# A change to a kernel

A Trainium2 kernel in raw Bass. Each change is traced through the code before it is run; then its result is given, and at the end why.

## The inputs

From the reference program:

~~~python
kernel_name = 'mk_gnn_resnorm_d2_gnn_r16_7bcd58'
~~~

The reference program's inputs, by name, type and shape:

~~~text
x: float32 [3125, 512]
src: int32 [53125]
dst: int32 [53125]
edge_attr_20: float32 [53125, 20]
edge_attr_4: float32 [53125, 4]
edge_weight: float32 [53125]
L0_gnn_Ws_self: float32 [3, 512, 512]
L0_gnn_Ws_neigh: float32 [3, 512, 512]
L0_gnn_bs: float32 [3, 512]
L1_gnn_w_in2f_s: float32 [128, 32]
L1_gnn_w_in2f_v: float32 [128, 32]
L1_gnn_W1: float32 [20, 32]
L1_gnn_b1: float32 [32]
L1_gnn_W2: float32 [32, 192]
L1_gnn_b2: float32 [192]
L1_gnn_w_f2o1_s: float32 [64, 128]
L1_gnn_w_f2o1_v: float32 [64, 128]
L1_gnn_w_f2o2_s: float32 [128, 128]
L1_gnn_w_f2o2_v: float32 [128, 128]
~~~

## The kernel

This version passes the check below. Parts that the changes do not touch are left out, as marked.

~~~python
import concourse.bass as bass
from concourse import mybir
F32 = mybir.dt.float32
F16 = mybir.dt.float16
BF16 = mybir.dt.bfloat16
I32 = mybir.dt.int32
ALU = mybir.AluOpType
ACT = mybir.ActivationFunctionType
AX = mybir.AxisListType
P = 128
N, E, D = 3125, 53125, 512
TILES = 25
TN = N // TILES
# ... lines 14 to 26 left out
CH = -(-E // P)
# ... lines 28 to 33 left out
EP = 125
EC = E // EP
NODES = 5
BLOCKS = TN // NODES
GB = N // NODES // EP
CODES = TILES * NODES
RUN = P + 1
PER_BANK = 4
PARTS = -(-BLOCKS // PER_BANK)
LAG = 6
CHUNK = NODES * TN
A_ROW = TILES * TN + 11
class Chain:
    def __init__(self, engine, sem, base=0):
        self.engine, self.sem, self.base, self.k = engine, sem, base, 0
    def link(self, ins):
        self.k += 1
        ins.then_inc(self.sem, 1)
        self.engine.wait_ge(self.sem, self.base + self.k)
class Region:
    def __init__(self, flat, size):
        self.flat, self.size, self.at = flat, size, 0
    def take(self, rows, shape, dt=F32, at=None):
        n = 1
        for k in shape:
            n *= k
        size = mybir.dt.size(dt)
        start = self.at if at is None else at
        end = start + n * size
        assert end <= self.size, (end, self.size)
        if at is None:
            self.at = -(-end // 32) * 32
        part = self.flat[0:rows, start // 2:end // 2]
        if dt != F16:
            part = part.bitcast(dt)
        names = "abc"[:len(shape)]
        return part.rearrange(f"p ({' '.join(names)}) -> p {' '.join(names)}", **dict(zip(names, shape)))
def gnn_kernel(nc, x, src, dst, src_n, pay, ws, wn, bs, w_in, w1, b1, w2, b2, wf1, wf2, out):
    def sb(name, shape, dt=F32):
        return nc.alloc_sbuf_tensor(name, shape, dt)
# ... lines 74 to 79 left out
    degrees = nc.dram_tensor("degrees", [N], F32).ap()
    msg_table = nc.dram_tensor("msg_table", [N, G], F32).ap()
    by_src = nc.dram_tensor("by_src", [(TILES + EXTRAS + 1) * WIN, PAY], F32).ap()
    extra = nc.dram_tensor("extra", [N, 2 * G], F32).ap()
    early_rows = nc.dram_tensor("early_rows", [TILES * P, GS * G], F32).ap()
    second_rows = nc.dram_tensor("second_rows", [P, GS * G], F32).ap()
    ident = sb("ident", [P, P])
    node_iota = sb("node_iota", [P, TN], BF16)
    node_iota32 = sb("node_iota32", [P, TN])
    tile_lo = sb("tile_lo", [P, BINS + 1])
    chunk_lo = sb("chunk_lo", [P, NODES])
    thr = sb("thr", [P, GB])
    ones32 = sb("ones32", [P, P])
    tri32 = sb("tri32", [P, P])
    bias = sb("bias", [P, LAYERS, D])
    wbuf = sb("wbuf", [P, 2, 2 * KC * D * 2], F16)
    weights = [wbuf[:, b, :].bitcast(F32).rearrange("p (a k n) -> p a k n", a=2, k=KC) for b in range(2)]
    tbuf = [sb(f"table{b}", [P, TILES * 2 * D], F16) for b in range(2)]
# ... lines 98 to 100 left out
    abuf = sb("abuf", [P, 3 * A_ROW], F16)
    a_wide = [abuf[:, b * A_ROW:b * A_ROW + TILES * TN].bitcast(BF16) for b in range(3)]
    a_tile = [a[0:TN, :].rearrange("p (a d) -> p a d", a=TILES) for a in a_wide]
# ... lines 104 to 109 stand in the diff
    h_t = [sb(f"h_t{b}", [P, KC, TN]) for b in range(2)]
    row_max = sb("row_max", [P, 1])
    row_pow = sb("row_pow", [P, 1], I32)
    row_inv_i = sb("row_inv_i", [P, 1], I32)
# ... lines 114 to 118 left out
    flags = sb("flags", [P, 4])
    rounds_i = sb("rounds_i", [1, 2], I32)
    sort_sb = sb("sort", [P, 7 * CH * 2], F16)
    sort = Region(sort_sb[:, :], 7 * CH * 4)
    src_i = sort.take(P, [CH], I32)
    bin_f = sort.take(P, [CH])
    rel_f = sort.take(P, [CH])
    in_bin = sort.take(P, [CH])
# ... lines 127 to 132 stand in the diff
    e_second = early.take(P, [GS], I32)
    e_f = early.take(P, [2, TILES, HALF])
    e_fs = early.take(P, [GS])
# ... lines 136 to 138 left out
    e_need = early.take(1, [3], I32)
# ... lines 140 to 151 left out
    extra_tile = sb("extra_tile", [1, EXTRAS], I32)
    extras_i = sb("extras_i", [1, 2], I32)
# ... lines 154 to 161 left out
    T_SIZE = TILES * 2 * D * 2
    low = Region(tbuf[1][:, :], 5 * 4 * D)
    runs = low.take(EP, [GB, EC], I32, at=0)
    part_d = low.take(EP, [GB, RUN], F32, at=0)
    part_q = low.take(EP, [GB, P], I32, at=2592)
    part_r = low.take(EP, [GB, P], F32, at=5184)
    wide_iota = low.take(P, [CHUNK], F32, at=0)
    count_f = low.take(TN, [NODES, TN], F32, at=2528)
    count_i = low.take(TN, [CHUNK], I32, at=5056)
    count_d = low.take(TN, [CHUNK], I32, at=7584)
    high = Region(tbuf[1][:, :], T_SIZE)
    high.at = 5 * 4 * D
    oh_b = [high.take(P, [BLOCKS, TN], BF16) for _ in range(2)]
# ... lines 175 to 189 stand in the diff
    g_cut = alias.take(P, [CH])
    g_b = alias.take(P, [CH])
    g_a = alias.take(P, [CH])
    g_tmp = alias.take(P, [CH])
    g_q = alias.take(P, [CH], I32)
    g_deg = alias.take(TN, [TN])
    g_part = alias.take(TN, [TN])
    g_ohb = alias.take(P, [TN], BF16)
    g_ohw = alias.take(P, [CHUNK], BF16)
    g_zero = alias.take(P, [D], BF16)
    g_spare_sb = sb("g_spare", [P, 1])
    g_spare = g_spare_sb[:, :]
    assert alias.at <= 5 * 4 * D + 4 * 6272
    pre = Region(abuf[:, :], 3 * A_ROW * 2)
    iota_i = pre.take(P, [CHUNK], I32)
    iota_s = pre.take(P, [256], I32)
    dst_i = pre.take(EP, [EC + 1], I32)
    dst_f = pre.take(EP, [EC + 1])
    diag = pre.take(EP, [EP])
    below = pre.take(EP, [GB, EP], BF16)
    dst_r = pre.take(EP, [GB, RUN], I32)
    src_r = pre.take(EP, [GB, P], I32)
# ... lines 212 to 217 stand in the diff
    f_state = [low.take(TN, [D], F32, at=6272), Region(tbuf[0][:, :], T_SIZE).take(TN, [D], F32, at=6272)]
    wreg = Region(wbuf[:, :, :].rearrange("p a k -> p (a k)"), 2 * 2 * KC * D * 4)
    m_relu = wreg.take(P, [NBLK, P])
# ... lines 221 to 225 left out
    treg = Region(tbuf[0][:, :], T_SIZE)
# ... lines 227 to 233 left out
    areg = Region(abuf[:, :], 3 * A_ROW * 2)
# ... lines 235 to 239 left out
    o_y = areg.take(P, [D])
# ... lines 241 to 250 left out
    p_agg = p_low
# ... lines 252 to 254 left out
    p_b = [p_top[:, 0:D], p_top[:, D:2 * D]]
# ... lines 256 to 280 left out
    s_ctp = [sem("codes_transposed0"), sem("codes_transposed1")]
    s_cols = sem("columns_ready")
    s_degn = sem("node_degrees_ready")
    s_degst = sem("degrees_stored")
    s_degld = sem("degrees_loaded")
    s_degt = sem("degrees_transposed")
    s_meta = sem("rounds_ready")
    s_ohb = sem("one_hot_b_ready")
    s_ohc = sem("one_hot_c_ready")
# ... lines 290 to 328 left out
    s_fc = sem("far_step")
# ... lines 330 to 388 left out
    RS_B = 1.0 / float(B) ** 0.5
    RS_M = 1.0 / float(2 * F) ** 0.5
# ... lines 391 to 396 stand in the diff
        return range(2 * p, min(2 * p + 2, TILES))
    def early_step(p, half):
# ... lines 399 to 407 left out
    def node_rows(t):
        return slice(t * TN, min(t * TN + P, N)), slice(0, min(P, N - t * TN))
# ... lines 410 to 413 left out
    def builder_of(w):
        return w - LAG if 0 <= w - LAG < TILES else None
# ... lines 416 to 453 left out
    with nc.Block() as block:
        @block.sync
        def _(sp):
            for s in (s_gst, s_fs, s_xfill, s_xs):
                sp.sem_inc(s, 1)
            def load_x(i):
                if i >= 2:
                    sp.wait_ge(s_tp, i - 1)
                rows, parts = node_rows(i)
                sp.dma_start(st_in[i % 2][parts, :], x[rows, :]).then_inc(s_x[i % 2], 16)
# ... lines 464 to 468 left out
            def store_adj(tb):
                sp.wait_ge(s_blke, PARTS * (tb + 1))
                sp.dma_start(adj[tb, :, :], bt_wide[tb % 2]).then_inc(s_bts[tb % 2], 16)
# ... lines 472 to 486 left out
            def load_adj(k, plane):
# ... lines 488 to 491 left out
                sp.dma_start(a_wide[k % 3],
                             adj[bass.ds(plane + k % TILES, 1), :, :].rearrange("a p k -> (a p) k")).then_inc(s_a[k % 3], 16)
# ... lines 494 to 498 left out
            def blank_extra_window(q):
                e = nc.s_assert_within(q * WIN + (TILES - 1) * WIN, TILES * WIN, (TILES + EXTRAS - 1) * WIN,
                                       skip_runtime_bounds_check_because="there are at most EXTRAS further windows")
                sp.dma_start(by_src[bass.ds(e, WIN), :].rearrange("(p j) k -> p j k", j=SLOTS), blank[:, :, :]).then_inc(s_xfill, 16)
# ... lines 503 to 509 left out
            def general_planes(q):
                sp.wait_ge(s_cols, 4)
                sp.dma_start(g_dst[:, :], dst[0:P * CH].rearrange("(p c) -> p c", p=P)).then_inc(s_gl, 16)
                sp.wait_ge(s_gdone, q)
                for plane in range(2):
                    sp.dma_start(adj[bass.ds(q + ((plane + 1) * TILES - 1), 1), :, :].rearrange("a p k -> (a p) k"),
                                 bt_wide[plane]).then_inc(s_gst, 16)
                wait_alone(sp, s_gst, q * 32 + 1)
            def far_planes(ps):
                def body(q):
                    n = q + ps * TILES
                    for i in (0, 1):
                        sp.wait_ge(s_sto[i], loads_of(ps * TILES + TILES - 1 - (ps + i) % 2))
                    if ps:
                        sp.wait_ge(s_acc, ps * TILES)
                    sp.dma_start(f_adj[ps % 2].rearrange("p a d -> p (a d)"),
                                 adj[bass.ds(q + (2 * TILES - 1), 1), 0:TN, :].rearrange("a p k -> (a p) k")).then_inc(s_fl, 16)
                    rows = states[bass.ds((n - 1) * P, TN), :]
                    sp.dma_start(f_state[ps % 2], rows).then_inc(s_fl, 16)
                    wait_alone(sp, s_fd, n)
                    sp.dma_start(rows, f_state[ps % 2]).then_inc(s_fs, 16)
                    wait_alone(sp, s_fs, n * 16 + 1)
                general(sp, body)
            blank_sums, blank_rows = (a.rearrange("n k -> (n k)").rearrange("(s p c) -> s p c", s=TILES, p=P) for a in (extra, msg_table))
            sp.dma_start(dst_i[:, :], bass.AP(dst.tensor, 0, [[EC, EP], [1, EC + 1]])).then_inc(s_dst, 16)
# ... lines 535 to 542 stand in the diff
            later = biases[1:] + consts + blocks
            for w in range(TILES):
                if w + 2 < TILES:
                    load_x(w + 2)
# ... lines 547 to 553 left out
                    blank_window(w - 12)
                if 8 <= w < 20:
                    if w == 8:
# ... lines 557 to 565 stand in the diff
                    sp.wait_ge(s_meta, 1)
                    general(sp, general_planes)
                    plane = sp.value_load(rounds_i[0:1, 1:2], min_val=1, max_val=TILES + 1) - 1
                if builder_of(w - 1) is not None:
# ... lines 570 to 572 left out
            for k in range(AGGS):
                ps = k // TILES
                if builder_of(TILES + k - 1) is not None:
                    store_adj(builder_of(TILES + k - 1))
                if first_tile(k):
                    store_state(k + TILES - 1)
                    far_planes(ps)
                    load_state(k)
                    if ps == 2:
# ... lines 582 to 591 left out
                if 8 <= k < 8 + TILES:
                    t = k - 8
                    sp.dma_start(blank_sums[t, :, :], zeros[:, 0:2 * N * G // (P * TILES)]).then_inc(s_zero, 16)
                    sp.dma_start(blank_rows[t, :, :], zeros[:, 0:N * G // (P * TILES)]).then_inc(s_zero, 16)
# ... lines 596 to 621 left out
            def extra_round(q):
# ... lines 623 to 627 left out
                sp.dma_start(x_win, by_src[bass.ds(e, WIN), :].rearrange("(p j) k -> p j k", j=SLOTS)).then_inc(s_xl, 16)
# ... lines 629 to 664 left out
        def _(pool):
            pool.iota(iota_i[:, :], [[1, CHUNK]], base=0, channel_multiplier=0).then_inc(s_iota, 1)
            pool.iota(iota_s[:, 0:BINS + 1], [[TN, BINS + 1]], base=0, channel_multiplier=0).then_inc(s_iota, 1)
            pool.iota(iota_s[:, 32:32 + GB], [[NODES * EP, GB]], base=0, channel_multiplier=NODES).then_inc(s_iota, 1)
            pool.memset(ident[:, :], 0.0).then_inc(s_iota, 1)
# ... lines 670 to 672 left out
            pool.memset(ones32[:, :], 1.0).then_inc(s_iota, 1)
            pool.iota(iota_s[:, 40:40 + NODES], [[CHUNK, NODES]], base=0, channel_multiplier=0).then_inc(s_iota, 1)
# ... lines 675 to 684 left out
            def gather_runs(to, of, idx, g, done):
                pool.indirect_dma_start(
                    out=to[:, g, :], out_offset=None, in_=of.rearrange("(e a) -> e a", a=1),
                    in_offset=bass.IndirectOffsetOnAxis(ap=idx[:, g:g + 1], axis=0)).then_inc(done, 16)
# ... lines 689 to 703 left out
            for k in range(PIECES):
                pool.wait_ge(s_pay[k % 2], loads_of(k))
                angles = scat_row[:, k % 2, :, PAY_Y:PAY_Y + YD]
                pool.tensor_tensor(angles, angles, scat_row[:, k % 2, :, PAY_C:PAY_C + 1].broadcast_to([P, PIECE, YD]), ALU.mult).then_inc(s_prep, 1)
                pool.tensor_copy(scat_row[:, k % 2, :, PAY_SRC], rel_f[:, k * PIECE:(k + 1) * PIECE]).then_inc(s_prep, 1)
# ... lines 709 to 717 left out
            def gather(rows, win, j, done):
                pool.indirect_dma_start(
                    out=rows[:, j, :], out_offset=None, in_=msg_table[:, :],
                    in_offset=bass.IndirectOffsetOnAxis(ap=win[:, j, PAY_DST:PAY_DST + 1].bitcast(I32), axis=0)).then_inc(done, 16)
# ... lines 722 to 737 left out
            for t in range(TILES):
# ... lines 739 to 743 left out
                pool.tensor_copy(e_idx[:, t, :], win_p[t % 3][:, 0:GS, PAY_DST].bitcast(I32)).then_inc(s_eidx, 1)
            def gather_slot(s, j, idx):
                pool.indirect_dma_start(
                    out=e_rows[s % 3][:, j, :], out_offset=None, in_=msg_table[:, :],
                    in_offset=bass.IndirectOffsetOnAxis(ap=idx, axis=0)).then_inc(s_eg[s % 3], 16)
# ... lines 749 to 802 left out
        def _(pe):
# ... lines 804 to 816 left out
            def transpose_keep(i):
# ... lines 818 to 821 left out
                for k in range(4):
                    cols = rows[:, 0:B] if k == 0 else rows[:, B:4 * B].rearrange("p (b c) -> p c b", c=C3)[:, k - 1, :]
                    last = pe.transpose(p_t[:, k * P:k * P + TN], cols, ident[0:TN, 0:TN])
                last.then_inc(s_tp, 1)
            def product(i, a, between=None):
                l = i // TILES
                if a == 0:
                    pe.wait_ge(s_ht, i + 1)
                    if i % TILES == 0 and l:
                        pe.wait_ge(s_w[l], 32)
                    if i >= 2:
                        pe.wait_ge(s_row, i - 1)
                else:
                    if i == 0:
                        pe.wait_ge(s_w[0], 16)
                    pe.wait_ge(s_own, i)
                to = p_n[i % 2] if a == 0 else p_s
                for k in range(KC):
                    if i == 0 and a == 0:
                        pe.wait_ge(s_w0[k], 16)
                    last = pe.matmul(to[0:TN, :], h_t[i % 2][:, k, :], weights[l % 2][:, a, k, :], start=k == 0, stop=k == KC - 1)
                    if k == KC - 1:
                        last.then_inc(s_pn if a == 0 else s_ps, 1)
                    if between:
                        between(a * KC + k)
            def message_product(i):
# ... lines 848 to 854 left out
                for k in range(4):
                    last = pe.matmul(p_n[i % 2][0:TN, k * F:(k + 1) * F], h_t[i % 2][:, k, :], w_in_sb[:, min(k, 1), :], start=True, stop=True)
# ... lines 857 to 862 stand in the diff
                if n >= 2:
                    pe.wait_ge(s_blke, n - 1)
                first = j * PER_BANK
                count = min(PER_BANK, BLOCKS - first)
# ... lines 867 to 882 stand in the diff
                    n = q * NODES + c - (NODES - 1)
                    wait_alone(pe, s_gev, n)
                    for b, (lo, hi) in enumerate(((0, 500), (500, CHUNK))):
                        pe.matmul(p_b[b][0:TN, 0:hi - lo], g_zero[:, 0:TN], g_zero[:, 0:hi - lo], start=True, stop=False)
                    with pe.Fori(0, CH) as s:
                        m = n * CH + s - (CH - 1)
                        wait_alone(pe, s_goh, m)
                        pe.matmul(p_b[0][0:TN, 0:500], g_ohb, g_ohw[:, 0:500], start=False, stop=False)
                        pe.matmul(p_b[1][0:TN, 0:CHUNK - 500], g_ohb, g_ohw[:, 500:CHUNK], start=False, stop=False).then_inc(s_gused, 1)
                    for b, (lo, hi) in enumerate(((0, 500), (500, CHUNK))):
                        last = pe.matmul(p_b[b][0:TN, 0:hi - lo], g_zero[:, 0:TN], g_zero[:, 0:hi - lo], start=False, stop=True)
                    last.then_inc(s_gacc, 1)
                wait_alone(pe, s_gdeg, q)
                pe.matmul(p_b[0][0:TN, 0:1], g_deg, ones32[0:TN, 0:1], start=True, stop=True).then_inc(s_gdp, 1)
            def far_sums(ps):
                def body(q):
                    n = q + ps * TILES
                    pe.wait_ge(s_own, (ps + 1) * TILES)
                    wait_alone(pe, s_fa, n)
                    for a in range(TILES):
                        for h in range(2):
                            last = pe.matmul(p_s[0:TN, :], f_adj[ps % 2][:, a, :], table[ps % 2][0:TN, a, h, :],
# ... lines 905 to 907 left out
            def bin_sums():
                pe.wait_ge(s_tot, 1)
                pe.wait_ge(s_blke, TILES * PARTS)
                pe.matmul(p_b[0][:, 0:BINS], tri32[:, :], tot[:, :], start=True, stop=True)
                pe.matmul(p_b[0][:, 64:64 + BINS], ones32[:, :], tot[:, :], start=True, stop=True).then_inc(s_pre, 1)
            def features(t):
# ... lines 914 to 918 left out
                for b in range(NBLK):
                    last = pe.transpose(p_feat[0:BLK * PAY, b * P:(b + 1) * P],
                                        win_p[t % 3][:, b * BLK:(b + 1) * BLK, :].rearrange("p j k -> p (j k)"), ident[:, :])
# ... lines 922 to 928 left out
            pe.matmul(p_b[0][0:EP, 0:EP], ones32[0:EP, 0:EP], diag[:, :], start=True, stop=True).then_inc(s_bcast, 1)
            transpose_x(0)
            for w in range(TILES):
# ... lines 932 to 949 stand in the diff
                if k >= 2:
                    pe.wait_ge(s_y, k - 1)
                tb = builder_of(TILES + k)
                for a in range(TILES):
                    if k and i < AGGS:
                        if a == 6:
                            transpose_y(i)
                        if a == 12:
                            product(i, 0)
                            product(i, 1)
# ... lines 960 to 964 left out
                    if tb is not None and a in BLOCKS_AT:
                        multiply_blocks(tb, BLOCKS_AT.index(a))
                    if k == 6 and a == 8:
                        bin_sums()
                    if k == 58 and a == 4:
                        pe.wait_ge(s_emax, 1)
                        for n in range(3):
                            top = pe.transpose(p_b[0][0:1, n * P:(n + 1) * P], e_max[:, n:n + 1], ident[:, :])
# ... lines 973 to 981 left out
                    if a in parts[:-1]:
                        pe.wait_ge(s_as, scaled_at[k, parts.index(a)])
# ... lines 984 to 1077 left out
            for step in (output_t, output_1, output_2):
                step(TILES - 1)
        @block.scalar
        def _(act):
# ... lines 1082 to 1089 left out
            def row_hi(i):
                act.wait_ge(s_inv, i + 1)
                act.activation(table[i // TILES % 2][0:TN, i % TILES, 0, :], p_n[i % 2][0:TN, :], ACT.Copy, scale=row_inv[0:TN, 0:1]).then_inc(s_hi, 1)
            def evict_blocks(tb, j):
                n = tb * PARTS + j
                act.wait_ge(s_blk, n + 1)
                if j == 0 and tb >= 2:
                    act.wait_ge(s_bts[tb % 2], loads_of(tb - 2))
                first = j * PER_BANK
                count = min(PER_BANK, BLOCKS - first)
# ... lines 1100 to 1123 stand in the diff
                act.wait_ge(done, (k - 1) * 2 + 1)
                act.activation(rstd[0:TN, :], rstd[0:TN, :], ACT.Exp, scale=-0.5).then_inc(done, 1)
            def message_rows(i):
# ... lines 1127 to 1130 left out
                act.activation(msg_row[t % 2][0:TN, :], p_n[i % 2][0:TN, 0:G], ACT.Copy, scale=RS_B).then_inc(s_mrow, 1)
            def features(t):
# ... lines 1133 to 1135 left out
                act.activation(feat_t[0:BLK * PAY, :, :].rearrange("p b e -> p (b e)"), p_feat[0:BLK * PAY, :], ACT.Copy).then_inc(s_ft, 1)
# ... lines 1137 to 1147 left out
            for k in range(AGGS):
                i = k + TILES - 1
                tb = builder_of(TILES + k)
# ... lines 1151 to 1190 left out
            def output_t(t):
# ... lines 1192 to 1194 left out
                act.activation(pairs_t[:, :, :], p_o[:, 0:2 * P].rearrange("p (k n) -> p k n", k=2)[:, :, 0:TN], ACT.Copy).then_inc(s_pt, 1)
            def output_1(t):
# ... lines 1197 to 1202 left out
                act.activation(o1[:, 1:4, :], p_o[:, P:4 * P].rearrange("p (k n) -> p k n", k=3)[:, :, 0:TN], ACT.Copy, scale=RS_M).then_inc(s_o1v, 1)
# ... lines 1204 to 1207 left out
            def extra_round(q):
# ... lines 1209 to 1211 left out
                act.activation(x_feat[0:BLK * PAY, :, :].rearrange("p b e -> p (b e)"), p_feat[0:BLK * PAY, :], ACT.Copy).then_inc(s_xa, 1)
# ... lines 1213 to 1249 left out
        def _(dve):
# ... lines 1251 to 1253 left out
            def chunks():
# ... lines 1255 to 1266 left out
                dve.tensor_scalar(diag[:, :], ident[0:EP, 0:EP], dst_f[:, EC - 1:EC], None, ALU.mult).then_inc(s_diag, 1)
# ... lines 1268 to 1272 left out
                dve.tensor_scalar(gidx[:, :], before[:, :], float(EC), None, ALU.mult).then_inc(s_gidx, 1)
# ... lines 1274 to 1276 left out
            def first_edges():
                dve.wait_ge(s_runs, 16 * GB)
                ch.link(dve.tensor_tensor(less[:, :, :], runs[:, :, :], thr_over(EC), ALU.is_lt))
                ch.link(dve.tensor_reduce(part_a[:, :, 0], less[:, :, :], AX.X, ALU.add))
                dve.scalar_tensor_tensor(out=gfirst[:, :], in0=before[:, :], scalar=float(EC), in1=part_a[:, :, 0], op0=ALU.mult, op1=ALU.add).then_inc(s_first, 1)
            def codes_first():
                for s in s_edges:
                    dve.wait_ge(s, 16 * GB)
                dve.tensor_tensor(part_d[:, :, :], dst_r[:, :, :], thr_over(RUN), ALU.subtract)
                ch.link(dve.tensor_scalar(part_q[:, :, :], src_r[:, :, :], 1.0 / TN, -0.496, ALU.mult, ALU.add))
                ch.link(dve.tensor_copy(part_a[:, :, :], part_q[:, :, :]))
                ch.link(dve.scalar_tensor_tensor(out=part_r[:, :, :], in0=part_a[:, :, :], scalar=-float(TN), in1=src_r[:, :, :], op0=ALU.mult, op1=ALU.add))
                ch.link(dve.tensor_scalar(part_c[:, :, :], part_r[:, :, :], float(TN), None, ALU.is_ge))
                ch.link(dve.tensor_tensor(part_a[:, :, :], part_a[:, :, :], part_c[:, :, :], ALU.add))
                ch.link(dve.scalar_tensor_tensor(out=part_b[:, :, :], in0=part_c[:, :, :], scalar=-float(TN), in1=part_r[:, :, :], op0=ALU.mult, op1=ALU.add))
            def codes_second():
                dve.tensor_scalar(part_r[:, :, :], part_d[:, :, 0:P], NODES - 0.5, 1000.0, ALU.is_gt, ALU.mult)
                ch.link(dve.scalar_tensor_tensor(out=part_c[:, :, :], in0=part_a[:, :, :], scalar=float(NODES), in1=part_d[:, :, 0:P], op0=ALU.mult, op1=ALU.add))
                dve.tensor_scalar(before[:, :], part_d[:, :, P], NODES - 0.5, None, ALU.is_lt)
# ... lines 1296 to 1311 stand in the diff
                dve.wait_ge(s_cols, 4)
                wait_alone(dve, s_gl, q * 16)
                gc = Chain(dve, s_gc, q * (Q_STEPS + NODES * C_STEPS) - (Q_STEPS + NODES * C_STEPS))
# ... lines 1315 to 1317 left out
                gc.link(dve.tensor_copy(g_tmp, src_i[:, :]))
                gc.link(dve.tensor_scalar(g_q, g_tmp, 1.0 / TN, -0.496, ALU.mult, ALU.add))
                gc.link(dve.tensor_copy(g_a, g_q))
                gc.link(dve.scalar_tensor_tensor(out=g_b, in0=g_a, scalar=-float(TN), in1=g_tmp, op0=ALU.mult, op1=ALU.add))
                gc.link(dve.tensor_scalar(g_tmp, g_b, float(TN), None, ALU.is_ge))
                gc.link(dve.scalar_tensor_tensor(out=g_b, in0=g_tmp, scalar=-float(TN), in1=g_b, op0=ALU.mult, op1=ALU.add))
                gc.link(dve.tensor_tensor(g_a, g_a, g_tmp, ALU.add))
                gc.link(dve.tensor_copy(g_code, g_dst))
                gc.link(dve.tensor_scalar(g_code, g_code, tile_lo[:, bass.ds(q - 1, 1)], None, ALU.subtract))
                dve.tensor_scalar(g_tmp, g_code, 0.0, 1e5, ALU.is_lt, ALU.mult)
                gc.link(dve.tensor_scalar(g_cut, g_code, TN - 0.5, 1e5, ALU.is_gt, ALU.mult))
                gc.link(dve.scalar_tensor_tensor(out=g_code, in0=g_a, scalar=float(TN), in1=g_code, op0=ALU.mult, op1=ALU.add))
# ... lines 1330 to 1332 left out
                with dve.Fori(0, NODES) as c:
                    n = q * NODES + c - (NODES - 1)
                    cc = Chain(dve, s_gc, q * (Q_STEPS + NODES * C_STEPS) + c * C_STEPS - (1 + NODES * C_STEPS))
                    cc.link(dve.tensor_scalar(g_cut, g_code, chunk_lo[:, bass.ds(c, 1)], None, ALU.subtract))
                    dve.sem_inc(s_gev, 1)
                    with dve.Fori(0, CH) as s:
                        m = n * CH + s - (CH - 1)
                        wait_alone(dve, s_gused, m)
                        dve.tensor_scalar(g_ohb, node_iota[:, :], g_b[:, bass.ds(s, 1)], None, ALU.is_equal)
                        dve.tensor_scalar(g_ohw, wide_iota, g_cut[:, bass.ds(s, 1)], None, ALU.is_equal).then_inc(s_goh, 1)
                    wait_alone(dve, s_gacc, n)
                    cc.link(dve.tensor_copy(count_f.rearrange("p a d -> p (a d)")[:, 0:500], p_b[0][0:TN, 0:500]))
                    cc.link(dve.tensor_copy(count_f.rearrange("p a d -> p (a d)")[:, 500:CHUNK], p_b[1][0:TN, 0:CHUNK - 500]))
                    cc.link(dve.tensor_copy(count_i, count_f.rearrange("p a d -> p (a d)")))
                    cc.link(dve.tensor_reduce(g_part, count_f.rearrange("p a d -> p d a"), AX.X, ALU.add))
                    cc.link(dve.tensor_tensor(g_deg, g_deg, g_part, ALU.add))
                    cc.link(dve.tensor_scalar(count_d, count_i, 255, None, ALU.bitwise_and))
                    cc.link(dve.tensor_copy(bt[0].rearrange("p a d -> p (a d)")[:, bass.ds(c * CHUNK, CHUNK)], count_d))
                    cc.link(dve.tensor_scalar(count_d, count_i, 8, None, ALU.logical_shift_right))
                    cc.link(dve.tensor_copy(count_f.rearrange("p a d -> p (a d)"), count_d))
                    cc.link(dve.tensor_copy(bt[1].rearrange("p a d -> p (a d)")[:, bass.ds(c * CHUNK, CHUNK)], count_f.rearrange("p a d -> p (a d)")))
                    assert cc.k == C_STEPS
                dve.sem_inc(s_gdone, 1)
                dve.sem_inc(s_gdeg, 1)
# ... lines 1357 to 1376 stand in the diff
                if part == 0:
                    dve.wait_ge(s_a[k % 3], loads_of(k, 3))
                dve.tensor_tensor(a_tile[k % 3][:, lo:hi, :], a_tile[k % 3][:, lo:hi, :],
                                  row_scale[k // TILES % 2][0:TN, lo:hi].unsqueeze(2).broadcast_to([TN, hi - lo, TN]), ALU.mult).then_inc(s_as, 1)
            def row_scales(i):
# ... lines 1382 to 1386 left out
                ch.link(dve.tensor_scalar(row_pow[0:TN, :], row_max[0:TN, :].bitcast(I32), 0x7F800000, None, ALU.bitwise_and))
                ch.link(dve.tensor_scalar(row_inv_i[0:TN, :], row_pow[0:TN, :], -1.0, float(254 << 23), ALU.mult, ALU.add))
# ... lines 1389 to 1418 left out
            def mean_plus_state(k):
# ... lines 1420 to 1423 left out
                dve.scalar_tensor_tensor(out=y[k % 2][0:TN, :], in0=p_agg[k % 2][0:TN, :], scalar=inv_deg[0:TN, k % TILES:k % TILES + 1],
# ... lines 1425 to 1438 left out
            def far_planes(ps):
                def body(q):
# ... lines 1441 to 1447 stand in the diff
                    dve.scalar_tensor_tensor(out=f_state[ps % 2], in0=p_s[0:TN, :], scalar=inv_deg[0:TN, bass.ds(q - 1, 1)],
                                             in1=f_state[ps % 2], op0=ALU.mult, op1=ALU.add).then_inc(s_fd, 1)
                general(dve, body)
            def bin_numbers():
                dve.wait_ge(s_srcn, 16)
                ch.link(dve.tensor_copy(rank[:, :], src_i[:, :]))
                ch.link(dve.tensor_scalar(place_i[:, :], rank[:, :], 1.0 / TN, -0.496, ALU.mult, ALU.add))
                ch.link(dve.tensor_copy(bin_f[:, :], place_i[:, :]))
                ch.link(dve.scalar_tensor_tensor(out=rank[:, :], in0=bin_f[:, :], scalar=-float(TN), in1=rank[:, :], op0=ALU.mult, op1=ALU.add))
                ch.link(dve.tensor_scalar(rank[:, :], rank[:, :], float(TN), None, ALU.is_ge))
                ch.link(dve.tensor_tensor(bin_f[:, :], bin_f[:, :], rank[:, :], ALU.add))
                ch.link(dve.tensor_copy(rank[:, :], src_i[:, :]))
                ch.link(dve.scalar_tensor_tensor(out=rel_f[:, :], in0=bin_f[:, :], scalar=-float(TN), in1=rank[:, :], op0=ALU.mult, op1=ALU.add))
                ch.link(dve.memset(place_f[:, :], 0.0))
            def count_bins(bins):
                for k in bins:
                    ch.link(dve.tensor_scalar(in_bin[:, :], bin_f[:, :], float(k), None, ALU.is_equal))
                    ch.link(dve.tensor_reduce(tot[:, k:k + 1], in_bin[:, :], AX.X, ALU.add))
            def scanned(to, of, zeros, first):
                return dve.tensor_tensor_scan(to, of, zeros, first, ALU.add, ALU.add)
            def bin_starts():
                dve.wait_ge(s_pre, 1)
                ch.link(dve.tensor_copy(totals[:, :], p_b[0][:, 64:64 + BINS]))
                ch.link(dve.tensor_tensor(over_m[:, :, :], totals[:, 0:TILES].unsqueeze(2).broadcast_to([P, TILES, EXTRAS]),
                                          steps[:, :].unsqueeze(1).broadcast_to([P, TILES, EXTRAS]), ALU.is_gt))
                ch.link(dve.tensor_reduce(more[:, :], over_m[:, :, :], AX.X, ALU.add))
                ch.link(scanned(more_end[:, :], more[:, :], zero_row[:, 0:TILES], 0.0))
# ... lines 1475 to 1479 left out
                ch.link(dve.scalar_tensor_tensor(out=base[:, :], in0=p_b[0][:, 0:BINS], scalar=-1.0, in1=base[:, :], op0=ALU.add, op1=ALU.add))
                ch.link(dve.tensor_tensor(tile_m[:, :, :], more_end[0:1, :].unsqueeze(1).broadcast_to([1, EXTRAS, TILES]),
                                          node_iota32[0:1, 0:EXTRAS].unsqueeze(2).broadcast_to([1, EXTRAS, TILES]), ALU.is_le))
# ... lines 1483 to 1486 left out
            def place_bins(bins):
                for k in bins:
                    ch.link(dve.tensor_scalar(in_bin[:, :], bin_f[:, :], float(k), None, ALU.is_equal))
                    ch.link(scanned(rank[:, :], in_bin[:, :], zero_row[:, 0:1].broadcast_to([P, CH]), base[:, k:k + 1]))
                    ch.link(dve.tensor_tensor(rank[:, :], rank[:, :], in_bin[:, :], ALU.mult))
                    ch.link(dve.tensor_tensor(place_f[:, :], place_f[:, :], rank[:, :], ALU.add))
            r, off, slot, win = place_f[:, :], rank[:, :], in_bin[:, :], bin_f[:, :]
            whole, n, m = place_i[:, :], src_i[:, :].bitcast(F32), place_i[:, :].bitcast(F32)
# ... lines 1495 to 1504 left out
            def places_last():
                ch.link(dve.tensor_scalar(whole, slot, 1.0 / SLOTS, -(SLOTS - 1) / (2.0 * SLOTS), ALU.mult, ALU.add))
                ch.link(dve.tensor_copy(n, whole))
                ch.link(dve.scalar_tensor_tensor(out=slot, in0=n, scalar=-float(SLOTS), in1=slot, op0=ALU.mult, op1=ALU.add))
                ch.link(dve.tensor_scalar(m, slot, float(SLOTS), None, ALU.is_ge))
                ch.link(dve.tensor_tensor(n, n, m, ALU.add))
                ch.link(dve.scalar_tensor_tensor(out=slot, in0=m, scalar=-float(SLOTS), in1=slot, op0=ALU.mult, op1=ALU.add))
# ... lines 1512 to 1515 left out
                ch.link(dve.scalar_tensor_tensor(out=slot, in0=r, scalar=float(SLOTS), in1=slot, op0=ALU.mult, op1=ALU.add))
                ch.link(dve.scalar_tensor_tensor(out=r, in0=win, scalar=float(WIN), in1=slot, op0=ALU.mult, op1=ALU.add))
# ... lines 1518 to 1522 left out
                dve.scalar_tensor_tensor(out=filt_h[t % 2][0:BLK * F, :, :], in0=m_exp[0:BLK * F, :, :], scalar=-LOG2,
                                         in1=m_relu[0:BLK * F, :, :], op0=ALU.add, op1=ALU.add).then_inc(s_mh, 1)
# ... lines 1525 to 1533 stand in the diff
                if w == TILES - 1:
                    scale(0, 0)
# ... lines 1536 to 1540 left out
                row_lo(w)
                own_part(w)
                if w == 2:
# ... lines 1544 to 1549 stand in the diff
                    mean_plus_state(k - 1)
                if k > 2 * TILES:
                    moments(k - 1)
                if builder_of(TILES + k + 1) is not None:
# ... lines 1554 to 1556 left out
                if k and builder_of(TILES + k + 1) is not None:
# ... lines 1558 to 1606 left out
            def group(t, g):
# ... lines 1608 to 1631 left out
                dve.tensor_tensor(av[n % 2][:, :, F:G].rearrange("p j (c f) -> p j c f", c=C3), v,
                                  w[:, :, 3, :].unsqueeze(2).broadcast_to([P, GS, C3, F]), ALU.mult).then_inc(s_av, 1)
# ... lines 1634 to 1643 left out
                dve.tensor_tensor(to[:, :, G + F:2 * G].rearrange("p j (c f) -> p j c f", c=C3),
                                  ab[:, :, :].unsqueeze(2).broadcast_to([P, GS, C3, F]), angle, ALU.mult).then_inc(s_m, 1)
# ... lines 1646 to 1659 left out
            def out_moments(t):
# ... lines 1661 to 1664 left out
                dve.scalar_tensor_tensor(out=o_y[0:TN, B:D].rearrange("p (d c) -> p c d", c=C3),
                                         in0=p_o[0:TN, B:D].rearrange("p (c d) -> p c d", c=C3), scalar=RS_B,
                                         in1=rows[:, B:D].rearrange("p (d c) -> p c d", c=C3), op0=ALU.mult, op1=ALU.add).then_inc(s_oy, 1)
# ... lines 1668 to 1767 left out
~~~

## The check

Each version is built for the chip and then run in the instruction-level simulator with its race detector on. The run must end, and the outputs must be finite and agree with the reference within bounds. A version can fail by a data race, a semaphore race, a deadlock, NaN or inf, wrong values, a read of memory that it has not written, or a refusal by the build. The simulator fills memory that was never written with NaN and refuses most reads of bytes that still belong to an earlier tile.

## Change 1, to the kernel above

~~~diff
--- before.py
+++ after.py
@@ -104,6 +104,7 @@
     st_in = [sb(f"st_in{b}", [P, D]) for b in range(2)]
     st_out = [sb(f"st_out{b}", [P, D]) for b in range(2)]
     inv_deg = sb("inv_deg", [P, TILES])
+    inv_far = sb("inv_far", [P, TILES])
     deg_row = sb("deg_row", [TILES, TN])
     deg_t = sb("deg_t", [P, TILES])
     y = [sb(f"y{b}", [P, D]) for b in range(2)]
@@ -127,6 +128,11 @@
     rank = sort.take(P, [CH])
     place_f = sort.take(P, [CH])
     place_i = sort.take(P, [CH], I32)
+    cols = Region(sort_sb[:, :], 7 * CH * 4)
+    cols.at = 4 * CH * 4
+    col_b = cols.take(P, [N // NODES])
+    col_c = cols.take(P, [(GB - 1) * EP])
+    col_last = sb("col_last", [P, EP])
     early = Region(sort_sb[:, :], 7 * CH * 4)
     e_rows = [early.take(P, [GS, G]) for _ in range(3)]
     e_idx = early.take(P, [TILES, GS], I32)
@@ -175,15 +181,11 @@
     oh_c = [high.take(P, [BLOCKS, CODES], BF16) for _ in range(2)]
     bt_wide = [high.take(P, [TILES * TN], BF16) for _ in range(2)]
     bt = [b[0:TN, :].rearrange("p (a d) -> p a d", a=TILES) for b in bt_wide]
-    col_b = high.take(P, [GB, EP], BF16)
-    col_c = high.take(P, [GB, EP], BF16)
     alias = Region(tbuf[1][:, :], T_SIZE)
     alias.at = 5 * 4 * D
     part_a = alias.take(EP, [GB, P])
     part_b = alias.take(EP, [GB, P])
     part_c = alias.take(EP, [GB, P])
-    in_node = alias.take(EP, [GB, NODES, P], BF16)
-    node_deg = alias.take(EP, [GB, NODES])
     alias.at = 5 * 4 * D
     g_dst = alias.take(P, [CH], I32)
     g_code = alias.take(P, [CH])
@@ -212,6 +214,8 @@
     before = pre.take(EP, [GB])
     gidx = pre.take(EP, [GB], I32)
     gfirst = pre.take(EP, [GB], I32)
+    in_node = pre.take(EP, [GB, NODES, P], BF16, at=4096)
+    node_deg = pre.take(EP, [GB, NODES], at=4096 + 6400)
     falls = oh_b[0].rearrange("p a d -> p (a d)")[0:EP, 0:EC]
     less = high.take(EP, [GB, EC], BF16, at=5 * 4 * D + 6272)
     f_adj = [low.take(TN, [TILES, TN], BF16, at=0), Region(tbuf[0][:, :], T_SIZE).take(TN, [TILES, TN], BF16, at=0)]
@@ -391,6 +395,7 @@
     IS3 = 1.0 / 3.0 ** 0.5
     IOTAS = 14
     BLOCKS_AT = (1, 4, 8, 10, 15, 18, 21)
+    BLOCK_STEPS = (0, 1, 3, 4, 5, 6, 7)
     def loads_of(i, bufs=2):
         return 16 * (i // bufs + 1)
     def early_tiles(p):
@@ -535,8 +540,8 @@
             load_x(0)
             for k in range(KC):
                 sp.dma_start(weights[0][:, 0, k, :], wn[0, k * P:(k + 1) * P, :]).then_inc(s_w0[k], 16)
+            load_x(1)
             load_weights(0, 1)
-            load_x(1)
             for to, of in biases[0:1]:
                 sp.dma_start(to, of).then_inc(s_bias, 16)
             sp.dma_start(src_i[:, :], src_n.rearrange("(p c) -> p c", p=P)).then_inc(s_srcn, 16)
@@ -557,9 +562,10 @@
                         sp.wait_ge(s_iota, IOTAS)
                     for to, of in later[(w - 8) * 2:(w - 7) * 2]:
                         sp.dma_start(to, of).then_inc(s_const, 16)
-                if w == 4:
+                if w == 12:
                     sp.wait_ge(s_degn, 1)
                     sp.dma_start(bass.AP(degrees.tensor, 0, [[NODES, EP], [NODES * EP, GB], [1, NODES]]), node_deg[:, :, :]).then_inc(s_degst, 16)
+                if w == 13:
                     sp.wait_ge(s_degst, 16)
                     sp.dma_start(deg_row[:, :], degrees.rearrange("(t d) -> t d", d=TN)).then_inc(s_degld, 16)
                 if w == LAG - 1:
@@ -857,6 +863,8 @@
                 last.then_inc(s_pn, 1)
             def multiply_blocks(tb, j):
                 if j == 0:
+                    if tb == 0:
+                        pe.wait_ge(s_cols, 4)
                     pe.wait_ge(s_ohb, tb + 1)
                     pe.wait_ge(s_ohc, tb + 1)
                 n = tb * PARTS + j
@@ -867,16 +875,16 @@
                 for b in range(count):
                     last = pe.matmul(p_b[n % 2][0:TN, b * CODES:(b + 1) * CODES], oh_b[tb % 2][:, first + b, :], oh_c[tb % 2][:, first + b, :], start=True, stop=True)
                 last.then_inc(s_blk, 1)
-            def transpose_codes():
+            def codes_first():
                 pe.wait_ge(s_codes, 1)
                 for g in range(GB - 1):
                     pe.transpose(p_b[0][:, g * EP:(g + 1) * EP], part_b[:, g, :], ident[0:EP, 0:EP])
-                    last = pe.transpose(p_b[1][:, g * EP:(g + 1) * EP], part_c[:, g, :], ident[0:EP, 0:EP])
-                last.then_inc(s_ctp[0], 1)
+                    pe.transpose(p_b[1][:, g * EP:(g + 1) * EP], part_c[:, g, :], ident[0:EP, 0:EP])
+                pe.matmul(p_agg[0][0:1, 0:1], flags[0:EP, 2:3], ones32[0:EP, 0:1], start=True, stop=True).then_inc(s_ctp[0], 1)
+            def codes_second():
                 pe.wait_ge(s_cols, 2)
                 pe.transpose(p_b[0][:, 0:EP], part_b[:, GB - 1, :], ident[0:EP, 0:EP])
-                pe.transpose(p_b[0][:, P:P + EP], part_c[:, GB - 1, :], ident[0:EP, 0:EP])
-                pe.matmul(p_b[1][0:1, 0:1], flags[0:EP, 2:3], ones32[0:EP, 0:1], start=True, stop=True).then_inc(s_ctp[1], 1)
+                pe.transpose(p_b[0][:, P:P + EP], part_c[:, GB - 1, :], ident[0:EP, 0:EP]).then_inc(s_ctp[1], 1)
             def general_counts(q):
                 pe.wait_ge(s_cols, 4)
                 with pe.Fori(0, NODES) as c:
@@ -932,18 +940,21 @@
                 if w + 1 < TILES:
                     transpose_x(w + 1)
                 tb = builder_of(w)
+                if w == LAG + 8:
+                    pe.wait_ge(s_degld, 16)
+                    pe.transpose(p_agg[1][0:TN, 0:TILES], deg_row[:, :], ident[0:TILES, 0:TILES]).then_inc(s_degt, 1)
+                def blocks_between(step):
+                    if tb is not None and step in BLOCK_STEPS:
+                        multiply_blocks(tb, BLOCK_STEPS.index(step))
+                product(w, 0, blocks_between)
+                if w == LAG - 1:
+                    codes_second()
+                product(w, 1, blocks_between)
+                if w == LAG - 2:
+                    codes_first()
                 if w == LAG - 1:
                     pe.wait_ge(s_meta, 1)
-                    pe.wait_ge(s_degld, 16)
-                    pe.transpose(p_b[1][0:TN, 0:TILES], deg_row[:, :], ident[0:TILES, 0:TILES]).then_inc(s_degt, 1)
                     general(pe, general_counts)
-                def blocks_between(step):
-                    if tb is not None and step < PARTS:
-                        multiply_blocks(tb, step)
-                product(w, 0, blocks_between)
-                product(w, 1, blocks_between)
-                if w == LAG - 2:
-                    transpose_codes()
             for k in range(AGGS):
                 ps, i = k // TILES, k + TILES - 1
                 parts = parts_of(k)
@@ -1100,24 +1111,27 @@
                 to = bt[tb % 2].rearrange("p a (b d) -> p b a d", d=NODES)[:, first:first + count, :, :]
                 of = p_b[n % 2][0:TN, 0:count * CODES].rearrange("p (b a d) -> p b a d", b=count, a=TILES)
                 act.activation(to, of, ACT.Copy).then_inc(s_blke, 1)
-            def columns():
+            def columns_first():
                 act.wait_ge(s_ctp[0], 1)
-                for b, col in enumerate((col_b, col_c)):
-                    act.activation(col[:, 0:GB - 1, :], p_b[b][:, 0:(GB - 1) * EP].rearrange("p (g e) -> p g e", e=EP), ACT.Copy).then_inc(s_cols, 1)
+                act.activation(col_b[:, 0:(GB - 1) * EP], p_b[0][:, 0:(GB - 1) * EP], ACT.Copy).then_inc(s_cols, 1)
+                act.activation(col_c[:, :], p_b[1][:, 0:(GB - 1) * EP], ACT.Copy).then_inc(s_cols, 1)
+            def columns_second():
                 act.wait_ge(s_ctp[1], 1)
-                for b, col in enumerate((col_b, col_c)):
-                    act.activation(col[:, GB - 1, :], p_b[0][:, b * P:b * P + EP], ACT.Copy).then_inc(s_cols, 1)
+                act.activation(col_b[:, (GB - 1) * EP:GB * EP], p_b[0][:, 0:EP], ACT.Copy).then_inc(s_cols, 1)
+                act.activation(col_last[:, :], p_b[0][:, P:P + EP], ACT.Copy).then_inc(s_cols, 1)
             transposed(0, ACT.Copy)
             for w in range(TILES):
                 if w + 1 < TILES:
                     transposed(w + 1, ACT.Copy)
-                if w == LAG - 2:
-                    columns()
+                if w == LAG - 1:
+                    columns_second()
                 tb = builder_of(w)
                 if tb is not None:
                     for j in range(PARTS):
                         evict_blocks(tb, j)
                 row_hi(w)
+                if w == LAG - 2:
+                    columns_first()
             def root(k, var=s_var, done=s_rstd):
                 act.wait_ge(var, k)
                 act.activation(rstd[0:TN, :], mv[0:TN, 1:2], ACT.Ln).then_inc(done, 1)
@@ -1296,16 +1310,19 @@
                 ch.link(dve.tensor_tensor(part_c[:, :, :], part_c[:, :, :], part_r[:, :, :], ALU.add))
                 ch.link(dve.tensor_reduce(flags[0:EP, 1:2], before[:, :], AX.X, ALU.max))
                 dve.tensor_tensor(flags[0:EP, 2:3], flags[0:EP, 0:1], flags[0:EP, 1:2], ALU.add).then_inc(s_codes, 1)
+            def in_nodes():
                 ch.link(dve.tensor_tensor(in_node[:, :, :, :], part_d[:, :, 0:P].unsqueeze(2).broadcast_to([EP, GB, NODES, P]),
                                           node_iota32[0:EP, 0:NODES].unsqueeze(1).unsqueeze(3).broadcast_to([EP, GB, NODES, P]), ALU.is_equal))
+            def degrees():
                 dve.tensor_reduce(node_deg[:, :, :], in_node[:, :, :, :], AX.X, ALU.add).then_inc(s_degn, 1)
-            def degrees_and_rounds():
-                dve.wait_ge(s_ctp[1], 1)
-                ch.link(dve.tensor_scalar(flags[0:1, 3:4], p_b[1][0:1, 0:1], 1.0, float(TILES), ALU.min, ALU.mult))
+            def rounds():
+                dve.wait_ge(s_ctp[0], 1)
+                ch.link(dve.tensor_scalar(flags[0:1, 3:4], p_agg[0][0:1, 0:1], 1.0, float(TILES), ALU.min, ALU.mult))
                 ch.link(dve.tensor_scalar(rounds_i[0:1, 1:2], flags[0:1, 3:4], 1.0, None, ALU.add))
                 dve.sem_inc(s_meta, 1)
+            def mean_factors():
                 dve.wait_ge(s_degt, 1)
-                ch.link(dve.tensor_scalar(deg_t[0:TN, :], p_b[1][0:TN, 0:TILES], 1.0, None, ALU.max))
+                ch.link(dve.tensor_scalar(deg_t[0:TN, :], p_agg[1][0:TN, 0:TILES], 1.0, None, ALU.max))
                 ch.link(dve.reciprocal(inv_deg[0:TN, :], deg_t[0:TN, :]))
             C_STEPS, Q_STEPS = 11, 14
             def general_counts(q):
@@ -1357,20 +1374,27 @@
                 wait_alone(dve, s_gdp, q)
                 ge = Chain(dve, s_gc, q * (Q_STEPS + NODES * C_STEPS) - 1)
                 ge.link(dve.tensor_scalar(g_part[:, 0:1], p_b[0][0:TN, 0:1], 1.0, None, ALU.max))
-                dve.reciprocal(inv_deg[0:TN, bass.ds(q - 1, 1)], g_part[:, 0:1])
+                dve.reciprocal(inv_far[0:TN, bass.ds(q - 1, 1)], g_part[:, 0:1])
                 assert gc.k + 1 == Q_STEPS
                 wait_alone(dve, s_gst, q * 32 + 1)
                 dve.memset(g_spare, 0.0)
             def one_hot_rows(tb):
                 if tb >= 2:
                     dve.wait_ge(s_blk, PARTS * (tb - 1))
-                dve.tensor_tensor(oh_b[tb % 2], col_b.rearrange("p g e -> p (g e)")[:, tb * BLOCKS:(tb + 1) * BLOCKS].unsqueeze(2).broadcast_to([P, BLOCKS, TN]),
-                                  node_iota[:, :].unsqueeze(1).broadcast_to([P, BLOCKS, TN]), ALU.is_equal).then_inc(s_ohb, 1)
+                if tb == (GB - 1) * EP // BLOCKS:
+                    dve.wait_ge(s_cols, 4)
+                for b in range(BLOCKS):
+                    n = tb * BLOCKS + b
+                    last = dve.tensor_scalar(oh_b[tb % 2][:, b, :], node_iota[:, :], col_b[:, n:n + 1], None, ALU.is_equal)
+                last.then_inc(s_ohb, 1)
             def one_hot_codes(tb):
                 if tb >= 2:
                     dve.wait_ge(s_blk, PARTS * (tb - 1))
-                dve.tensor_tensor(oh_c[tb % 2], col_c.rearrange("p g e -> p (g e)")[:, tb * BLOCKS:(tb + 1) * BLOCKS].unsqueeze(2).broadcast_to([P, BLOCKS, CODES]),
-                                  node_iota[:, :].unsqueeze(1).broadcast_to([P, BLOCKS, CODES]), ALU.is_equal).then_inc(s_ohc, 1)
+                for b in range(BLOCKS):
+                    n, m = tb * BLOCKS + b, tb * BLOCKS + b - (GB - 1) * EP
+                    code = col_c[:, n:n + 1] if m < 0 else col_last[:, m:m + 1]
+                    last = dve.tensor_scalar(oh_c[tb % 2][:, b, :], node_iota[:, 0:CODES], code, None, ALU.is_equal)
+                last.then_inc(s_ohc, 1)
             def scale(k, part):
                 parts = parts_of(k)
                 lo, hi = parts[part], parts[part + 1]
@@ -1441,7 +1465,9 @@
                     n = q + ps * TILES
                     wait_alone(dve, s_fl, n * 32)
                     far = f_adj[ps % 2]
-                    fc = Chain(dve, s_fc, n - 1)
+                    fc = Chain(dve, s_fc, n + TILES - 1 if ps else 2 * q - 2)
+                    if ps == 0:
+                        fc.link(dve.tensor_copy(inv_deg[0:TN, bass.ds(q - 1, 1)], inv_far[0:TN, bass.ds(q - 1, 1)]))
                     fc.link(dve.tensor_tensor(far, far, row_scale[ps % 2][0:TN, :].unsqueeze(2).broadcast_to([TN, TILES, TN]), ALU.mult))
                     dve.tensor_scalar(far, far, 256.0, None, ALU.mult).then_inc(s_fa, 1)
                     wait_alone(dve, s_fp, n)
@@ -1525,9 +1551,9 @@
             chunks()
             for w in range(TILES):
                 if w == LAG - 1:
-                    degrees_and_rounds()
+                    rounds()
                     general(dve, general_counts)
-                    dve.wait_ge(s_cols, 4)
+                    dve.wait_ge(s_cols, 2)
                 if builder_of(w + 1) is not None:
                     one_hot_rows(builder_of(w + 1))
                     one_hot_codes(builder_of(w + 1))
@@ -1544,6 +1570,12 @@
                     codes_first()
                 if w == 3:
                     codes_second()
+                if w == LAG + 3:
+                    in_nodes()
+                if w == LAG + 4:
+                    degrees()
+                if w == LAG + 8:
+                    mean_factors()
             for k in range(AGGS):
                 ps, i = k // TILES, k + TILES - 1
                 if k:
~~~

### Trace

1. Hunks, in order.
 - `inv_far`: new 100 B tensor.
 - `cols`: places `col_b` and `col_c` (fp32) in the sort buffer. `col_last` is a new 500 B tensor.
 - The old bf16 `col_b`/`col_c` leave `high`, and `in_node`/`node_deg` leave `alias`. The latter two go to `pre` (abuf) at 4096 and 10496.
 - `BLOCK_STEPS`: which product steps carry block products.
 - SP: `load_x(1)` goes before `load_weights(0, 1)`. The degree store moves to w=12 and the reload to w=13.
 - PE: `multiply_blocks(0)` waits `s_cols` 4. `transpose_codes` splits into `codes_first` (end of w=4) and `codes_second` (w=5, between the two products). The flag product goes to `p_agg[0]` and the degree transpose to `p_agg[1]` at w=14.
 - ACT: `columns_first` after `row_hi(4)`, `columns_second` at w=5.
 - DVE: `in_nodes`, `degrees`, `rounds` and `mean_factors` are split. General counts write `inv_far`. One-hots become 25 `tensor_scalar` calls each. `far_planes` copies `inv_far`. The wait before the first one-hots falls from `s_cols` 4 to 2.

2. Space in the sort buffer. CH = 416, so each piece is 1664 B and the region is 11648 B. `cols.at` = 6656. `col_b` takes 625*4 = 2500 B, 6656..9156. `col_c` starts at 9184 and takes 2000 B, ending at 11184. Both fit. They cover `rank`, `place_f` and `place_i`. `bin_numbers` writes those three; the last one-hot, tb=24, is issued at k=4. The call of `bin_numbers` is in left-out lines, so nothing is concluded there.

3. Space in `pre`. `iota_i` 0..2500, `iota_s` 2528..3552, `dst_i` 3552..5256, `dst_f` 5280..6984, `diag` 7008..7508, `below` 7520..8770, `dst_r` 8800..11380, `src_r` from 11392. `in_node` 4096..10496 and `node_deg` 10496..10596 cover `dst_i` to `dst_r`. `codes_first` on DVE reads `dst_r` at w=2, and `in_nodes` writes at w=9 on the same engine after many chained waits. `part_d` lies in `low` at 0, outside the one-hot area. `wide_iota`, `count_f`, `count_i` and `count_d` in `low` are for general rounds. The load of `a_wide[1]` against the `node_deg` store depends on left-out lines.

4. Operand rules for the new one-hots. `dve.tensor_scalar(oh_b[tb % 2][:, b, :], node_iota[:, :], col_b[:, n:n + 1], None, ALU.is_equal)` has a [P,1] fp32 scalar in SBUF, and the Trainium skill's vector engine page lets a pointer scalar be read at its own dtype. CODES = TN = 125, so `node_iota[:, 0:CODES]` is in range. `col_last[:, m:m + 1]` with m = 0..124 serves n = 500..624, which are tb 20..24; `tb == 500 // 25` = 20 waits `s_cols` 4 before them. The values' source is covered for every tb.

5. `s_cols` has ACT as its only printed incrementer: 1, 2 from `columns_first`, 3, 4 from `columns_second`. PE `codes_second` waits 2 before it reuses `p_b[0]`, after both evictions. `multiply_blocks(0)` waits 4 before writing `p_b`. The PSUM side is ordered.

6. Do the removed SBUF waits matter? The old DVE line at w=5 was `dve.wait_ge(s_cols, 4)`, which implied that every transpose of `part_b` and `part_c` had finished. The new line is `dve.wait_ge(s_cols, 2)`, which implies only `codes_first`, groups 0..3.

7. Which bytes follow that wait? The `alias` region starts at 5*4*512 = 10240 in `tbuf[1]`. `part_a` is 5*128*4 = 2560 B, 10240..12800; `part_b` 12800..15360; `part_c` 15360..17920. The `high` region also starts at 10240 in `tbuf[1]`. `oh_b[0]` is 25*125*2 = 6250 B, 10240..16490; `oh_b[1]` is 16512..22762. Group GB-1 = 4 of `part_b` is 12800 + 4*512 = 14848..15360. That lies inside `oh_b[0]`: rows are 250 B, so b = 18..20 write it. Group 4 of `part_c` is 17408..17920, inside `oh_b[1]`.

8. Run w=5. DVE: `rounds()` waits `s_ctp[0]` 1 (PE end of w=4), then the general part, then `s_cols` 2, then `one_hot_rows(0)`. For tb=0 neither `if tb >= 2` nor the tb=20 wait applies, so the 25 writes to `oh_b[0]` go at once. PE: `transpose_x(6)`, then `product(5, 0, ...)`, then `codes_second()`: `pe.wait_ge(s_cols, 2)` and `pe.transpose(p_b[0][:, 0:EP], part_b[:, GB - 1, :], ...)`.

9. Does anything put that transpose before the DVE writes? Its completion is told by `s_ctp[1]`, which only ACT now waits on; ACT turns it into `s_cols` 3 and 4. DVE waits for neither before tb=20. `rounds` formerly waited `s_ctp[1]` and now waits `s_ctp[0]`. PE's general part comes after `codes_second`, and `s_meta`, its input, is raised by DVE, not awaited by it. The remaining DVE work of w=5, `row_lo(5)` and `own_part(5)` included, follows the one-hots in program order. No path exists.

10. Is there the opposite order, write before read? PE waits `s_ohb` only in `multiply_blocks`, from w=6 on. So read and write are unordered both ways. PE must first run four matmuls of `product(5, 0)`, so DVE may well overwrite the codes first, giving wrong last-group columns.

11. Other places. `fc` base: ps=0 links take 2q-1 and 2q, base 2q-2, total 50 after q=25. For ps=1, n = q+25, base n+24 = q+49, so q=1 gives 50. The count agrees. `BLOCK_STEPS` has 7 entries, and PARTS = ceil(25/4) = 7. The `p_agg[0]` flag product is read by DVE after `s_ctp[0]`; no printed neighbour writes that bank at w=4..5.

12. Weighing. The unordered pair in steps 7 to 10 is reached at w=5 on every run: PE reads `part_b` group 4 while DVE writes `oh_b[0]` over the same bytes. With the race detector on, that is expected to be reported before any value is compared. The left-out `bin_numbers` placement and `load_adj` waits come later. The forecast is a data race in SBUF.

Verdict before the run: it fails with a data race (chance of passing: 5 in 100).

### Result

The version failed with a data race.

~~~text
RaceCondition: Single-core race (core 0)
WRITE(table1) without proper synchronization with prior op READ(table1) which is PE instruction #83, but this WRITE is only synchronized with PE instructions through #74.
Prior Instruction I-5043 :  PE Matmult wait:S[columns_ready]>=2 out=[dt.float32@top_set:[[1024, 128], [1, 125]]] in=[dt.float32@ident_set:[[128, 125], [1, 125]], dt.float32@table1_set+3712:[[12800, 125], [1, 128]]] start_tensor_calc=True stop_tensor_calc=True is_transpose=True tile_size=(128, 128) tile_position=(0, 0) 
Current Instruction I-16546 : DVE TensorScalarPtr out=[dt.bfloat16@table1_set+7370:[[25600, 128], [1, 125]]] in=[dt.bfloat16@node_iota_set:[[125, 128], [1, 125]], dt.float32@sort_set+1682:[[2912, 128], [1, 1]]] op0=AluOpType.is_equal reverse0=False op1=AluOpType.bypass reverse1=False apply_transpose=False is_tensor_scalar_addr=False is_scalar_tensor_tensor=False is_tensor_tensor_scan=False negate_second_output=False 
~~~

## Trying a fix

Steps 6 to 9 found this fault. The message's table1 offset +3712 in fp32 is byte 14848, group 4 of `part_b`. The write at +7370 in bf16 is byte 14740, row b = 18 of `oh_b[0]`. DVE needs `s_ctp[1]` before its one-hots.

~~~diff
--- before.py
+++ after.py
@@ -1555,4 +1555,5 @@
                     general(dve, general_counts)
                     dve.wait_ge(s_cols, 2)
+                    dve.wait_ge(s_ctp[1], 1)
                 if builder_of(w + 1) is not None:
                     one_hot_rows(builder_of(w + 1))
~~~

`s_ctp[1]` rises on the last transpose of `codes_second`, so both group-4 reads precede the writes to `oh_b[0]` and, at w=6, `oh_b[1]`. No deadlock shows: `product(5, 0)` waits for `s_row` 4 and `codes_second` for `s_cols` 2, both likely fed by DVE work of earlier rounds. What may still surface is a hidden fault: `bin_numbers` over `col_b`, or `load_adj` over `in_node` in abuf, both placed by left-out lines. Chance of passing: 77 in 100.

The patched version gave wrong values.

~~~text
output 0 (3125, 512): relative error 9.994e-02 (under 2e-2 is asked for); farthest at (2957, 364): -1.8048901557922363 for -0.41361886262893677
~~~

### A second try, on top of the first

The first patch cured its race, and a hidden fault now shows: relative error 9.994e-02, farthest at row 2957, tile 23. DVE builds that tile's one-hots at k=3, from `col_b` columns 575 to 599. `col_b` fills bytes 6656 to 9156 of the sort buffer; `place_f` starts at 8320, so it covers columns 416 to 624. `bin_numbers` ends with `dve.memset(place_f[:, :], 0.0)`. PE wants `s_tot` at k=6, so its call, in left-out lines, likely comes before the last one-hots, at k=4. Both sides run on DVE, which waits for each step of `bin_numbers` through `ch.link`, so no race is reported, and the late columns read as zeros. `col_b = cols.take(P, [N // NODES])` set this off. `col_c` lies under `rank`'s neighbours `place_f` and `place_i` likewise. The patch moves both to bytes that the bin steps never write.

~~~diff
--- before.py
+++ after.py
@@ -129,8 +129,4 @@
     place_f = sort.take(P, [CH])
     place_i = sort.take(P, [CH], I32)
-    cols = Region(sort_sb[:, :], 7 * CH * 4)
-    cols.at = 4 * CH * 4
-    col_b = cols.take(P, [N // NODES])
-    col_c = cols.take(P, [(GB - 1) * EP])
     col_last = sb("col_last", [P, EP])
     early = Region(sort_sb[:, :], 7 * CH * 4)
@@ -182,4 +178,6 @@
     bt_wide = [high.take(P, [TILES * TN], BF16) for _ in range(2)]
     bt = [b[0:TN, :].rearrange("p (a d) -> p a d", a=TILES) for b in bt_wide]
+    col_b = high.take(P, [N // NODES])
+    col_c = low.take(P, [(GB - 1) * EP], at=7776)
     alias = Region(tbuf[1][:, :], T_SIZE)
     alias.at = 5 * 4 * D
~~~

`col_b` takes bytes 47872 to 50372 of 51200, where the old bf16 pair lay. `col_c` takes 7776 to 9776 of `low`, past `part_r`, and serves only tiles 0 to 19, before the second table likely grows there. `runs` shares a few bytes but is read before `s_codes`. General rounds overwrite `col_c` through `count_d`, when the fast planes go unused. The unseen place of `bin_numbers` is the main doubt, since the degrees moved too. Chance of passing: 77 in 100.

The patched version passed the check.

The run confirms that the wait on `s_ctp[1]` with both column buffers outside the sort buffer passes; it was not run on a chip. The patch cures the race and the second fault. That `bin_numbers` wrote over `col_b` remains a guess at left-out lines. No run moved `col_b` and left `col_c` in the sort buffer, so the move of `col_c` is not proven necessary. The bytes that `col_c` shares with `runs` are 724, from 7776 to 8500, more than the few that the second try names. As for the first try, `s_cols` is raised by ACT, and DVE's `s_codes` reaches it only through PE's `s_ctp[0]`. The reported race implies that the check's run entered no general round before the one-hots, so the overlap of `count_d` with `col_c` was not tried. It gives up the packing in the sort buffer and part of the earlier start of the one-hots.

## Why change 1 failed

The overlap is older than the change. Three DVE waits at w=5 protected it: `dve.wait_ge(s_ctp[1], 1)` and `dve.wait_ge(s_degt, 1)` in `degrees_and_rounds`, the latter raised by a PE transpose behind those of the codes, and `dve.wait_ge(s_cols, 4)`, since ACT raised 3 and 4 only after `s_ctp[1]`. The change turned the first into a wait on `s_ctp[0]`, moved the second to w=14 and lowered the third to 2, and the first and third now cover only the `codes_first` transposes. The deciding rule is in the Trainium skill, page "Trainium Architecture — The Big Picture": engines run in parallel and only semaphores order them.

The second fault has another rule: a buffer laid over another must keep its bytes until its last read. ACT fills `col_b` and DVE reads it; an overwrite that is ordered between the two, as one on DVE that DVE waits for before the read would be, gives wrong values and no race report. The old columns stood in `high`, outside the sort buffer; `col_b` has to last until k=4. The runs show that the placement in the sort buffer was at fault, and leave the writer unseen.

On a chip (not run) the last group of codes could be overwritten before its transpose, giving wrong counts.

The trace in hindsight. The forecast of a data race was right, with the right cause, and steps 7 to 9 decided it. One claim is too wide. Step 12 says that the pair is reached "on every run". The body of DVE's `general_counts` still begins with `dve.wait_ge(s_cols, 4)`, so a run that enters a general round before the one-hots does order the pair. Steps 8 and 9 pass over that wait too. The race is in a run with no general round.

Step 2 left open whether `bin_numbers` overwrites `col_b` and `col_c`, because its call stands in left-out lines. The first try gave wrong values and the patched version passed, so the open point in step 2 hid a real second fault, while the place of the call is still not shown. Step 4 closes with "The values' source is covered for every tb", which holds for the waits and not for how long the bytes last. Step 3 left the `a_wide` loads against the `node_deg` store to left-out lines. The patched version kept that layout and passed.

To carry over. When a wait is lowered or a handoff is split in two, list every reader the old count covered, and compare their byte ranges with what the waiting engine writes next, including buffers aliased under other names. When a buffer moves onto another's bytes, compare its last read with every write after its fill, under any name there, also on the same engine, where no race is reported once waits such as those of `ch.link` order the write.
